# A change to a kernel

A Trainium2 kernel in Tile for eight cores. Each change is traced through the code before it is run; then its result is given, and at the end why.

## The inputs

From the reference program:

~~~python
kernel_name = 'mk_seq_postln_d1_jaxref_r8_cc7ee3'
~~~

The reference program's inputs, by name, type and shape, before any split over the cores:

~~~text
L0_attn_x: bfloat16 [4, 1024, 128]
L0_attn_Wq: bfloat16 [128, 128]
L0_attn_bq: bfloat16 [128]
L0_attn_Wk: bfloat16 [128, 128]
L0_attn_bk: bfloat16 [128]
L0_attn_Wv: bfloat16 [128, 128]
L0_attn_bv: bfloat16 [128]
L0_attn_Wo: bfloat16 [128, 128]
L0_attn_bo: bfloat16 [128]
L0_attn_phase_modulators: bfloat16 [16, 16]
L0_attn_interference_weights: bfloat16 [16]
L0_ffn_router_w: bfloat16 [128, 9]
L0_ffn_router_b: bfloat16 [9]
L0_ffn_w1: bfloat16 [8, 128, 512]
L0_ffn_w2: bfloat16 [8, 512, 128]
~~~

## The kernel

This version passes the check below. Parts that the changes do not touch are left out, as marked.

~~~python
import math
import ml_dtypes
import numpy as np
from concourse import bass, mybir
N_CORES = 8
H, W, D = 16, 16, 8
E_DIM = 128
SEQ, QN = 1024, 512
KT = SEQ // 128
QC = QN // 128
J = 3
NE, F = 8, 512
EPS = 1e-5
LOG2E = 1.0 / math.log(2.0)
T_SCALE = LOG2E / math.sqrt(D) * 256.0
MAGIC = 12582912.0
TWO_PI = 2.0 * math.pi
TWO_PI_HI = 6.28125
PI_HI = 3.140625
KERR = 2.7e-18 * 1000000.0
LIMIT = (100.0 * 256.0 / T_SCALE) ** 2
VS = 32 * H
BF = mybir.dt.bfloat16
# ... lines 24 to 27 left out
ALU = mybir.AluOpType
ACT = mybir.ActivationFunctionType
AX = mybir.AxisListType
NT = 2 * H
PA_BUFS, UD_BUFS, UP_BUFS, NZ_BUFS, NM_BUFS = 4, 6, 3, 12, 3
GROUPS = ((0, 8), (8, 16), (16, 24), (24, 28), (28, 30), (30, 32))
def grp(T):
    return next(g for g in GROUPS if g[0] <= T < g[1])
def n_chunks(g):
    return 2 if g[1] - g[0] == 8 else 4
def slots(T):
    n_act = 4 if T % 5 == 2 else 3
    gd = T % 4
    order = [(gd + k) % 4 for k in range(4)]
    lin = [(g, 0) for g in order] + [(g, 1) for g in order[:4 - n_act]]
    act = [(g, 1) for g in order[4 - n_act:]]
    if n_act == 3:
        a, b, c = order[1:]
        seq = [(gd, 0, 0), (a, 0, 0), (gd, 0, 1), (b, 0, 0), (c, 0, 0), (gd, 0, 2), (a, 0, 1), (gd, 1, 0), (b, 0, 1), (c, 0, 1),
               (gd, 1, 1), (a, 0, 2), (gd, 1, 2), (b, 0, 2), (c, 0, 2)]
    else:
        seq = [(g, 0, j) for j in range(J) for g in order]
    assert len(seq) == J * len(lin)
    return [(T, g, i, j) for g, i, j in seq], [(T, g, i, 0) for g, i in act]
def plan():
    STEP, DT, LAT = 0.265, 0.02, 0.25
    lin, act, need = [], [], {}
    for T in range(NT):
# ... lines 56 to 63 left out
    ops = []
    free = dict(PE=0.0, ACT=0.5, DVE=0.6, POOL=0.0)
    done = {}
    queue = {g: [] for g in range(4)}
    cur = {g: None for g in range(4)}
    bufs = dict(ACT=PA_BUFS, DVE=UD_BUFS, POOL=UP_BUFS)
    owner, sc_free, rel = {}, [0.0, 0.0], []
    score_n, evac_n, full_prev = 0, 0, False
    norm_q, rb_out, wo_q, wo_cnt = [], [], [], 0
    nz_free, nm_free = NZ_BUFS, NM_BUFS
    pre = dict(PE=[], ACT=[], DVE=[], POOL=[])
    for hv in range(2):
        pre["PE"].append((("vproj", hv), 1.7, 0.8 + 1.7 * hv, None, False))
    for hv, j in ((0, 0), (1, 0), (0, 1), (1, 1), (0, 2), (1, 2)):
        pre["DVE"].append((("vscale", hv, j), 1.15, 0.0, ("vproj", hv), False))
    for n in range(12):
        pre["PE"].append((("proj", n), 0.25, 6.0 + 1.2 * n, None, True))
        pre["ACT"].append((("hi", n), 0.5, 0.0, ("proj", n), False))
        if n < 9:
            pre["DVE"].append((("lo", n), 0.66, 0.0, ("hi", n), False))
        else:
            pre["PE"].append((("nrm", n), 0.3, 0.0, ("hi", n), False))
    for eng, key, dur, dep in (("DVE", ("chk", 0), 0.5, ("nrm", 11)), ("PE", ("chk", 1), 0.5, ("chk", 0)),
                               ("DVE", ("chk", 2), 0.7, ("chk", 1)), ("PE", ("chk", 3), 0.1, ("chk", 2)),
                               ("DVE", ("chk", 4), 0.3, ("chk", 3))):
        pre[eng].append((key, dur, 0.0, dep, False))
    nz_done, zc_done, norm_n = 0, 0, 0
    t = 0.0
    def have(key, lat=LAT):
        return key in done and done[key] + lat <= t
    def run(eng, dur, op, key=None):
        ops.append((t, len(ops), op))
        free[eng] = t + dur
        if key:
            done[key] = t + dur
    while wo_cnt < NT:
        for r in [r for r in rel if r[0] <= t]:
            rel.remove(r)
            bufs[r[1]] += 1
        for eng in pre:
            if free[eng] <= t and pre[eng]:
                key, dur, t0, dep, sc = pre[eng][0]
                if t >= t0 and (dep is None or have(dep)):
                    ok = [x for x in sc_free if x <= t] if sc else [0]
                    if ok:
                        if sc:
                            sc_free.remove(ok[0])
                        pre[eng].pop(0)
                        run(eng, dur, key, key)
                        if key[0] == "lo" or (key[0] == "hi" and key[1] >= 9):
# ... lines 114 to 135 left out
        if free["DVE"] <= t:
# ... lines 137 to 140 left out
            elif rb_out and have(("rb", rb_out[0])) and nm_free:
                T = rb_out.pop(0)
# ... lines 143 to 147 left out
        for eng, dur in (("DVE", 1.2), ("POOL", 3.65)):
# ... lines 149 to 157 left out
        if free["PE"] <= t:
# ... lines 159 to 171 left out
            elif norm_q and sc_ok and have(("recip", grp(norm_q[0])[0])) and (
                    len(rb_out) == 0 and (t - done.get(("norm", norm_q[0] - 1), 0) > 5 or nz_free < 3 or score_n == 4 * H)):
                T = norm_q.pop(0)
# ... lines 175 to 178 left out
            elif wo_q and have(("norm", wo_q[0])):
                T = wo_q.pop(0)
# ... lines 181 to 184 left out
            else:
                mms = []
                for g in range(4):
# ... lines 188 to 193 left out
                    if cur[g]:
                        k, kt = cur[g]
                        T = k[0]
# ... lines 197 to 217 left out
    ident = np.eye(128, dtype=np.float32)
    sel = np.zeros((128, 248), np.float32)
# ... lines 220 to 227 left out
    tab = np.concatenate([sel, blk, seliw.reshape(128, -1)], 1)
# ... lines 229 to 231 left out
def input_shard_spec():
    return {"L0_attn_x": (("core_a", "core_b"), None, None)}
def kernel(tc, ins, outs):
# ... lines 235 to 242 left out
    def row(name):
        return ins[name][:].rearrange("(o n) -> o n", o=1)
    half = nc.sync.partition_id() % 2
    with tc.sbuf_pool(name="const", bufs=1) as cp, \
# ... lines 247 to 249 left out
        wp = wp_cm.__enter__()
        sp_cm = tc.sbuf_pool(name="setup", bufs=1)
        sp = sp_cm.__enter__()
        xk = sp.tile([128, KT, E_DIM], BF, name="xk")
        ident = sp.tile([128, 128], BF, name="ident")
        pmb = sp.tile([128, W * H], BF, name="pmb")
        wraw = sp.tile([128, 3, 128], BF, name="wraw")
        braw = sp.tile([1, 3, 128], BF, name="braw")
        mask = cp.tile([128, 2], F32, name="mask")
        tab = sp.tile([128, tab_np.shape[1]], BF, name="tab")
        identf = cp.tile([128, 128], F32, name="identf")
        iw16 = sp.tile([16, 1], BF, name="iw16")
        bo = cp.tile([1, 128], BF, name="bo")
        xq = cp.tile([128, QC, E_DIM], BF, name="xq")
        rw = cp.tile([128, NE + 1], BF, name="rw")
        rb = cp.tile([1, NE + 1], BF, name="rb")
        nc.sync.dma_start(out=xk[:].rearrange("p (u c) e -> p u (c e)", u=2), in_=x[0].rearrange("(u p c) e -> p u (c e)", u=2, p=128))
        nc.scalar.dma_start(out=pmb[:], in_=ins["L0_attn_phase_modulators"][:, :].rearrange("w h -> (w h)").partition_broadcast(128))
        nc.sync.dma_start(out=ident[:], in_=ident_d[:, :])
        nc.scalar.dma_start(out=wraw[:, 0, :], in_=ins["L0_attn_Wq"][:, :])
        nc.sync.dma_start(out=wraw[:, 1, :], in_=ins["L0_attn_Wk"][:, :])
        nc.sync.dma_start(out=braw[:, 0, :], in_=row("L0_attn_bq"))
        nc.sync.dma_start(out=braw[:, 1, :], in_=row("L0_attn_bk"))
        nc.sync.dma_start(out=mask[:], in_=mask_d[:, :])
        nc.sync.dma_start(out=wraw[:, 2, :], in_=ins["L0_attn_Wv"][:, :])
        nc.sync.dma_start(out=braw[:, 2, :], in_=row("L0_attn_bv"))
        nc.sync.dma_start(out=tab[:], in_=tab_d[:, :])
        nc.sync.dma_start(out=identf[:], in_=identf_d[:, :])
        nc.sync.dma_start(out=iw16[:], in_=ins["L0_attn_interference_weights"][:].rearrange("(n o) -> n o", o=1))
        nc.sync.dma_start(out=bo[:], in_=row("L0_attn_bo"))
        nc.sync.dma_start(out=xq[:], in_=x[0, bass.ds(half * QN, QN), :].rearrange("(p c) e -> p c e", p=128))
        nc.sync.dma_start(out=rw[:], in_=ins["L0_ffn_router_w"][:, :])
        nc.sync.dma_start(out=rb[:], in_=row("L0_ffn_router_b"))
        woe = cp.tile([128, H, 128], BF, name="woe")
        wo_v = ins["L0_attn_Wo"][:, :].rearrange("(h d) e -> d h e", d=D)
        ENGINES = {mybir.EngineType.PE, mybir.EngineType.Activation, mybir.EngineType.DVE, mybir.EngineType.Pool}
        scratch = sp.tile([128, 1], F32, name="scratch")
        ones = cp.tile([1, 128], BF, name="ones")
        wpad = sp.tile([128, 2, 16, 4, 8], BF, name="wpad")
        bpad = sp.tile([1, 2, 16, 4, 8], BF, name="bpad")
        vst = cp.tile([128, J * KT * VS + 16], BF, name="vst")
        c2 = sp.tile([128, W * H], F32, name="c2")
        kk = sp.tile([128, W * H], F32, name="kk")
        cexp = cp.tile([128, W * H], F32, name="cexp")
        cdve = cp.tile([128, W * H], F32, name="cdve")
        xkT = sp.tile([128, SEQ], BF, name="xkT")
        bcol = cp.tile([128, 10], F32, name="bcol")
        mbc = cp.tile([128, 8], F32, name="mbc")
        QT = [cp.tile([128, QN], BF, name=f"QT{i}") for i in range(4)]
        KTt = [cp.tile([128, SEQ], BF, name=f"KT{i}") for i in range(4)]
        projs, his, sqs = {}, {}, {}
        half_pe = nc.tensor.partition_id() % 2
        xq_cols = xkT[:, bass.ds(half_pe * QN, QN)]
        def vblk(j, k0, k1, lo, hi):
            return vst[:, 16 + (j * KT + k0) * VS:16 + (j * KT + k1) * VS].rearrange("p (a m) -> p a m", m=32)[:, :, lo:hi]
        def wblk(n, i):
            return wpad[:, n, 4 * i:4 * i + 4].rearrange("p g r d -> p (g r d)")
        def pad_heads(eng, dst, src, n, h0, h1):
            eng.tensor_copy(dst[:, n, h0:h1], src[:, n, D * h0:D * h1].rearrange("p (h d) -> p h d", d=D).unsqueeze(2).to_broadcast([src.shape[0], h1 - h0, 4, D]))
        def emit_proj(n):
            if n < 9:
# ... lines 311 to 315 left out
            if n == 9:
                nps = pp.tile([128, 2], F32, name="nbp", tag="zc", bufs=1)
                for k in range(2):
                    nc.tensor.matmul(nps[:, k:k + 1], lhsT=braw[:, k, :], rhs=ones[:, 0:1], start=True, stop=True)
                nc.scalar.copy(bcol[:, 8:10], nps[:])
            projs[n] = pp.tile([128, 512], F32, name="pj", tag="sc", bufs=2)
            nc.tensor.matmul(projs[n][:], lhsT=w_, rhs=xq_cols if m == 0 else xkT[:, 512 * cc:512 * cc + 512], start=True, stop=True)
        def split_hi(ps, m, i):
            hi_t = sp.tile([128, 512], BF, name="hi_t", bufs=2)
            nc.scalar.activation(hi_t[:], ps, ACT.Identity, bias=mbc[:, 4 * m + i:4 * m + i + 1], scale=mask[:, m:m + 1])
            return hi_t
        def split_lo(dst, ps, hi_t, m, i):
            nc.vector.scalar_tensor_tensor(dst, ps, bcol[:, 4 * m + i:4 * m + i + 1], hi_t[:], op0=ALU.add, op1=ALU.add)
        def emit_hi(n):
            if n < 9:
                i, m = n // 3 + 1, min(n % 3, 1)
                his[n] = split_hi(projs[n][:], m, i)
            else:
                m = min(n - 9, 1)
                sqs[n] = sp.tile([128, 512], BF, name="sq", bufs=2)
                nc.scalar.activation(sqs[n][:], projs[n][:], ACT.Square, bias=bcol[:, 8 + m:9 + m])
        def emit_lo(n):
            i, m, cc = n // 3 + 1, min(n % 3, 1), max(n % 3 - 1, 0)
            dst = QT[i][:] if m == 0 else KTt[i][:, 512 * cc:512 * cc + 512]
            split_lo(dst, projs[n][:], his[n], m, i)
        with tc.manual_schedule(engines=ENGINES):
            nc.gpsimd.memset(vst[:, J * KT * VS:], 0.0)
            nc.gpsimd.memset(vst[:, 12 * VS:24 * VS].rearrange("p (a m) -> p a m", m=32)[:, :, 0:16], 0.0)
            pad_heads(nc.gpsimd, wpad, wraw, 0, 0, 4)
            pad_heads(nc.gpsimd, wpad, wraw, 1, 0, 4)
            for j in range(J):
                nc.gpsimd.memset(vblk(j, 0, KT, 8, 9), scales[j])
            for n in range(2):
                pad_heads(nc.gpsimd, wpad, wraw, n, 4, 16)
            nc.vector.memset(ones[:], 1.0)
            nc.vector.memset(scratch[:], 0.0)
            nc.scalar.activation(scratch[:], scratch[:], ACT.Sin)
            nc.vector.memset(vst[:, 0:12 * VS].rearrange("p (a m) -> p a m", m=32)[:, :, 0:16], 0.0)
            nc.vector.tensor_scalar(kk[:], pmb[:], 1.0 / math.pi, MAGIC, op0=ALU.mult, op1=ALU.add)
            nc.vector.tensor_scalar(kk[:], kk[:], MAGIC, None, op0=ALU.subtract)
            nc.vector.scalar_tensor_tensor(c2[:], kk[:], -PI_HI, pmb[:], op0=ALU.mult, op1=ALU.add)
            nc.vector.scalar_tensor_tensor(c2[:], kk[:], -(math.pi - PI_HI), c2[:], op0=ALU.mult, op1=ALU.add)
            nc.vector.tensor_scalar(c2[:], c2[:], 3.1415925, -3.1415925, op0=ALU.min, op1=ALU.max)
            for hv in range(2):
                tp = pp.tile([128, 512], BF, name="tp", tag="pv", bufs=2)
                for c in range(4):
                    nc.tensor.transpose(tp[:, 128 * c:128 * c + 128], xk[:, 4 * hv + c, :], ident[:])
                if hv == 1:
                    for n in range(2):
                        pad_heads(nc.vector, bpad, braw, n, 0, 16)
                (nc.scalar.copy if hv == 0 else nc.vector.tensor_copy)(xkT[:, 512 * hv:512 * hv + 512], tp[:])
            bps = pp.tile([128, 10], F32, name="bps", tag="wo", bufs=1)
            for n in range(2):
                for i in range(4):
                    nc.tensor.matmul(bps[:, 4 * n + i:4 * n + i + 1], lhsT=bpad[:, n, 4 * i:4 * i + 4].rearrange("p g r d -> p (g r d)"), rhs=ones[:, 0:1], start=True, stop=True)
            nc.vector.tensor_copy(bcol[:, 0:8], bps[:, 0:8])
            for n in range(2):
                nc.vector.tensor_scalar(mbc[:, 4 * n:4 * n + 4], bcol[:, 4 * n:4 * n + 4], mask[:, n:n + 1], None, op0=ALU.mult)
            nc.scalar.activation(c2[:], c2[:], ACT.Sin)
            blocks = []
            for m, cc, tag, bufs in ((0, 0, "zc", 1), (1, 0, "pv", 2), (1, 1, "pv", 2)):
                ps = pp.tile([128, 512], F32, name="pj0", tag=tag, bufs=bufs)
                nc.tensor.matmul(ps[:], lhsT=wblk(m, 0), rhs=xkT[:, 512 * cc:512 * cc + 512] if m else xq_cols, start=True, stop=True)
                blocks.append((KTt[0][:, 512 * cc:512 * cc + 512] if m else QT[0][:], ps, split_hi(ps[:], m, 0), m))
            nc.scalar.activation(scratch[:], scratch[:], ACT.Exp)
            nc.vector.tensor_tensor(c2[:], c2[:], c2[:], op=ALU.mult)
            for dst, ps, hi_t, m in blocks:
                split_lo(dst, ps[:], hi_t, m, 0)
            nc.vector.tensor_scalar(cdve[:], c2[:], -0.5, 0.5, op0=ALU.mult, op1=ALU.add)
            nc.vector.tensor_scalar(cexp[:], c2[:], -math.log(2.0) / 256.0, math.log(2.0) / 256.0, op0=ALU.mult, op1=ALU.add)
        vps = {}
        def emit_vproj(hv):
            vps[hv] = ps = pp.tile([128, 512], F32, name="pv0", tag="wo" if hv == 0 else "zc", bufs=1)
            for c in range(4):
                kt = 4 * hv + c
                nc.tensor.matmul(ps[:, 128 * c:128 * c + 128], lhsT=xkT[:, 128 * kt:128 * kt + 128], rhs=wraw[:, 2, :], start=True, stop=False)
                nc.tensor.matmul(ps[:, 128 * c:128 * c + 128], lhsT=ones[:], rhs=braw[:, 2, :], start=False, stop=True)
        def emit_vscale(hv, j):
            src = vps[hv][:].rearrange("p (a d) -> p a d", d=D)
            hi_v, lo_v = vblk(j, 4 * hv, 4 * hv + 4, 0, 7), vblk(j, 4 * hv, 4 * hv + 4, 9, 16)
            nc.vector.tensor_scalar(vblk(j, 4 * hv, 4 * hv + 4, 0, 8), src, scales[j], None, op0=ALU.mult)
            nc.vector.scalar_tensor_tensor(lo_v, src[:, :, 0:7], scales[j], hi_v, op0=ALU.mult, op1=ALU.subtract)
        sel = cp.tile([128, 248], F32R, name="sel")
        selb = cp.tile([128, 16, 128], F32R, name="selb")
        iwc = cp.tile([128, 2], F32, name="iwc")
        rwf = cp.tile([128, NE + 1], F32, name="rwf")
        flag = cp.tile([1, 1], I32, name="flag")
        chk = {}
        def emit_nrm(n):
            if n == 9:
                chk["np"] = pp.tile([128, KT + QC, H], F32, name="nps", tag="zc", bufs=1)
            for c in range(4):
                nc.tensor.matmul(chk["np"][:, 4 * (n - 9) + c, :], lhsT=sqs[n][:, 128 * c:128 * c + 128], rhs=tab[:, 248:264], start=True, stop=True)
        def emit_chk(k):
            if k == 0:
                chk["nm"] = sp.tile([128, 2, H], F32, name="nm")
                for n, (a, b) in enumerate(((0, QC), (QC, QC + KT))):
                    nc.vector.tensor_reduce(chk["nm"][:, n, :], chk["np"][:, a:b, :].rearrange("p c h -> p h c"), axis=AX.X, op=ALU.max)
            elif k == 1:
                chk["nmp"] = pp.tile([16, 2, 128], F32, name="nmp", tag="zc", bufs=1)
                for n in range(2):
                    nc.tensor.transpose(chk["nmp"][:, n, :], chk["nm"][:, n, :], identf[:])
            elif k == 2:
                nmx = sp.tile([16, 2], F32, name="nmx")
                chk["pr"] = sp.tile([16, 1], F32, name="nprod")
                nc.vector.tensor_reduce(nmx[:], chk["nmp"][:], axis=AX.X, op=ALU.max)
                nc.vector.tensor_tensor(chk["pr"][:], nmx[:, 0:1], nmx[:, 1:2], op=ALU.mult)
            elif k == 3:
                chk["pt"] = pp.tile([1, 16], F32, name="npt", tag="zc", bufs=1)
                nc.tensor.transpose(chk["pt"][:], chk["pr"][:], identf[0:16, 0:16])
                chk["iw"] = pp.tile([128, 2], F32, name="iwp", tag="zc", bufs=1)
                for par in range(2):
                    nc.tensor.matmul(chk["iw"][:, par:par + 1], lhsT=tab[0:16, 264 + 128 * par:392 + 128 * par], rhs=iw16[:], start=True, stop=True)
            else:
                nmax = sp.tile([1, 1], F32, name="nmax")
                nc.vector.tensor_reduce(nmax[:], chk["pt"][:], axis=AX.X, op=ALU.max)
                nc.vector.tensor_scalar(flag[:], nmax[:], LIMIT, None, op0=ALU.is_le)
                nc.vector.tensor_scalar(flag[:], flag[:], -1.0, 1.0, op0=ALU.mult, op1=ALU.add)
                nc.vector.tensor_copy(iwc[:], chk["iw"][:])
                nc.gpsimd.tensor_copy(sel[:], tab[:, 0:248])
                nc.gpsimd.tensor_copy(selb[:].rearrange("p v (s m) -> p (v s) m", m=16), ident[:].unsqueeze(2).to_broadcast([128, 128, 16]))
                nc.gpsimd.memset(woe[:], 0.0)
                nc.gpsimd.tensor_copy(rwf[:], rw[:])
                for s in range(8):
                    nc.sync.dma_start(out=woe[16 * s:16 * s + 8, :, :], in_=wo_v)
                    nc.sync.dma_start(out=woe[16 * s + 9:16 * s + 16, :, :], in_=wo_v[0:7])
        t16s, scs, tiles, pvs, nzs, zcs, rs, rbps, nms = {}, {}, {}, {}, {}, {}, {}, {}, {}
        pools = {}
        def col_of(T, g, i):
            w, h = 4 * (2 * (T % 2) + i) + g, T // 2
            return slice(w * H + h, w * H + h + 1)
        def emit_score(h, c):
            i, g = h // 4, h % 4
            if c == 0:
                t16s[h] = tp16.tile([128, SEQ * QN // 128], I16, name="t16", bufs=2)
            ps = scs[h, c] = pp.tile([128, 1024], F32, name="sc", tag="sc", bufs=2)
            for b in range(2):
                kt = 2 * c + b
                nc.tensor.matmul(ps[:, 512 * b:512 * b + 512], lhsT=KTt[i][32 * g:32 * g + 24, 128 * kt:128 * kt + 128],
                                 rhs=QT[i][32 * g:32 * g + 24, :], start=True, stop=True)
        def emit_evac(h, c):
            nc.scalar.activation(t16s[h][:, 1024 * c:1024 * c + 1024], scs[h, c][:], ACT.Copy, scale=T_SCALE)
        def emit_act_exp(key):
            T, g, i, j = key
            tiles[key] = pt = wp.tile([128, SEQ * QN // 128], BF, name="pa", bufs=PA_BUFS)
            nc.scalar.activation(pt[:], t16s[T // 2][:], ACT.Exp, scale=cexp[:, col_of(T, g, i)])
        def emit_lin_exp(key, on_pool):
            T, g, i, j = key
            if on_pool:
                ut = wp.tile([128, SEQ * QN // 128], I16, name="up", bufs=UP_BUFS)
            else:
                ut = wp.tile([128, SEQ * QN // 128], I16, name="ud", bufs=UD_BUFS)
            tiles[key] = ut.bitcast(BF)
            (nc.gpsimd if on_pool else nc.vector).tensor_scalar(
                ut[:], t16s[T // 2][:], cdve[:, col_of(T, g, i)], 16256.0 + 128.0 * shifts[j], op0=ALU.mult, op1=ALU.add)
        def emit_pv(mms):
            for (T, g, i, j), kt, first, last in mms:
                if T not in pvs:
                    pvs[T] = pp.tile([128, QN], F32, name="pv", tag="pv", bufs=2)
                base = (j * KT + kt) * VS + 32 * (T // 2) + (16 if i == 0 else 0)
                nc.tensor.matmul(pvs[T][32 * g:32 * g + 32, :], lhsT=vst[:, base:base + 32],
                                 rhs=tiles[T, g, i, j][:, 512 * kt:512 * kt + 512], start=first, stop=last)
        def emit_nz(T):
            if T == 0:
                sp_cm.__exit__(None, None, None)
                pools["cm"] = tc.sbuf_pool(name="norm", bufs=1, reuse_waits="tile")
                pools["nz"] = pools["cm"].__enter__()
            nzs[T] = pools["nz"].tile([128, QN], F32R, name="nz", bufs=NZ_BUFS)
            nc.scalar.copy(nzs[T][:], pvs[T][:])
        def emit_zc(T):
            a, b = grp(T)
            n, nch = b - a, n_chunks((a, b))
            cw, rows = QN // nch, 128 // nch
            if T == a:
                zcs[a] = pp.tile([128, cw], F32, name="zc", tag="zc", bufs=1)
            offs = [rows * c + 8 * tl for c in range(nch) for tl in range(T - a, rows // 8, n)]
            for k, off in enumerate(offs):
                c = off // rows
                nc.tensor.matmul(zcs[a][:], lhsT=sel[:, 120 - off:248 - off], rhs=nzs[T][:, cw * c:cw * c + cw],
                                 start=(T == a and k == 0), stop=(T == b - 1 and k == len(offs) - 1))
        def emit_recip(a):
            cw = QN // n_chunks(grp(a))
            rs[a] = pools["nz"].tile([128, cw], F32R, name="r", bufs=2)
            with nc.allow_low_precision(reason="float32r holds what the matmul reads"):
                nc.vector.reciprocal(rs[a][:], zcs[a][:])
        def emit_rb(T):
            a, b = grp(T)
            nch = n_chunks((a, b))
            cw, rows = QN // nch, 128 // nch
            rbps[T] = pp.tile([128, QN], F32, name="rbp", tag="sc", bufs=2)
            for c in range(nch):
                nc.tensor.matmul(rbps[T][:, cw * c:cw * c + cw], lhsT=selb[:, rows * c // 8 + T - a, :], rhs=rs[a][:], start=True, stop=True)
        def emit_norm(T):
            nms[T] = pools["nz"].tile([128, QN], BF, name="nm", bufs=NM_BUFS)
            nc.vector.scalar_tensor_tensor(nms[T][:], nzs[T][:].bitcast(F32), iwc[:, T % 2:T % 2 + 1], rbps[T][:], op0=ALU.mult, op1=ALU.mult)
        def emit_wo(T, last):
            if "wo" not in pools:
                pools["wo"] = pp.tile([128, QC, E_DIM], F32, name="wo", tag="wo", bufs=1)
                for c in range(QC):
                    nc.tensor.matmul(pools["wo"][:, c, :], lhsT=ones[:], rhs=bo[:], start=(c == 0), stop=False)
            wo = pools["wo"]
            for c in range(QC):
                nc.tensor.matmul(wo[:, c, :], lhsT=nms[T][:, 128 * c:128 * c + 128], rhs=woe[:, T // 2, :],
                                 start=False, stop=last and c == QC - 1)
# ... lines 520 to 522 left out
        res = cp.tile([128, QC, E_DIM], F32, name="res")
# ... lines 524 to 526 left out
        w1 = tp16.tile([128, NE, F], BF, name="w1", tag="t16", bufs=2)
        w2 = tp16.tile([128, NE, 4, E_DIM], BF, name="w2", tag="t16", bufs=2)
# ... lines 529 to 535 left out
        with tc.If(unsafe, preferred_fallthrough_block=False):
            with tc.sbuf_pool(name="redo", bufs=1) as fp:
                att = fp.tile([128, H, QC, D], F32, name="att")
                iwr = fp.tile([128, W], BF, name="iwr")
                iwf = fp.tile([128, W], F32, name="iwf")
                wof = fp.tile([128, E_DIM], BF, name="wof")
                bof = fp.tile([128, E_DIM], BF, name="bof")
# ... lines 543 to 552 left out
                with tc.For_i(0, H * QC, 1) as n:
                    qh = fp.tile([24, 128], BF, name="qh")
                    kh = fp.tile([24, SEQ], BF, name="kh")
                    nc.sync.dma_start(out=qh[:], in_=qd[bass.ds(n * 32, 24), :])
                    nc.sync.dma_start(out=kh[:], in_=kd[bass.ds((n // QC) * 32, 24), :])
                    acc = fp.tile([128, SEQ], F32, name="facc")
                    s0 = fp.tile([128, SEQ], F32, name="fs0")
                    sps = pp.tile([128, 1024], F32, name="fsc", tag="sc", bufs=2)
# ... lines 561 to 564 left out
                    with tc.For_i(0, W, 1) as w:
                        s_ = fp.tile([128, SEQ], F32, name="fs")
                        z_ = fp.tile([128, SEQ], F32, name="fz")
                        n_ = fp.tile([128, SEQ], F32, name="fn")
                        cw = fp.tile([128, 1], F32, name="fcw")
                        nmx_ = fp.tile([128, 1], F32, name="fm")
                        sm_ = fp.tile([128, 1], F32, name="fsum")
# ... lines 572 to 589 left out
                    op_ = pp.tile([128, D], F32, name="fo", tag="zc", bufs=1)
                    pt_ = fp.tile([128, SEQ], BF, name="fp")
                    for hv in range(2):
                        tps = pp.tile([128, 512], F32, name="ft", tag="pv", bufs=2)
# ... lines 594 to 600 left out
                tps = pp.tile([128, 512], F32, name="ft2", tag="pv", bufs=2)
                fat = fp.tile([128, 512], BF, name="fat")
                attc = fp.tile([128, QC, E_DIM], F32, name="attc")
                nc.vector.tensor_copy(attc[:].rearrange("p c (h d) -> p c h d", h=H), att[:].rearrange("p h c d -> p c h d"))
                for c in range(QC):
                    nc.tensor.transpose(tps[:, 128 * c:128 * c + 128], attc[:, c, :], identf[:])
                nc.vector.tensor_copy(fat[:], tps[:])
                rps = pp.tile([128, QC, E_DIM], F32, name="fr", tag="zc", bufs=1)
                for c in range(QC):
                    nc.tensor.matmul(rps[:, c, :], lhsT=fat[:, 128 * c:128 * c + 128], rhs=wof[:], start=True, stop=True)
                nc.vector.tensor_tensor(res[:], xq[:], bof[:].unsqueeze(1).to_broadcast([128, QC, E_DIM]), op=ALU.add)
                nc.vector.tensor_tensor(res[:], res[:], rps[:], op=ALU.add)
        with tc.sbuf_pool(name="tail", bufs=1, reuse_waits="tile") as wp:
            st = wp.tile([128, 2, QC, 6], F32, name="st")
            mv = wp.tile([128, 2, QC, 2], F32, name="mv")
            std = wp.tile([128, 2, QC], F32, name="std")
            rstd = wp.tile([128, 2, QC], F32, name="rstd")
            mhalf = wp.tile([128, QC], F32, name="mhalf")
            epst = wp.tile([128, 1], F32, name="epst")
            onesf = wp.tile([1, 128], F32, name="onesf")
            rbf = wp.tile([1, NE + 1], F32, name="rbf")
            dummy = wp.tile([1, 1], F32, name="dummy")
            x1 = wp.tile([128, QC, E_DIM], F32, name="x1")
            x1T = wp.tile([128, QN], BF, name="x1T")
            x1Tf = wp.tile([128, QN], F32, name="x1Tf")
            pr = wp.tile([128, QC, NE + 1], F32, name="pr")
            den = wp.tile([128, QC, NE + 1], F32, name="den")
            sm = wp.tile([128, QC], F32, name="sm")
            top = wp.tile([128, QC, 8], F32, name="top")
            lgs = wp.tile([128, QC, NE + 1], F32, name="lgs")
            rest = wp.tile([128, QC, NE + 1], F32, name="rest")
            gate = wp.tile([128, QC, NE + 1], F32, name="gate")
            gx = wp.tile([128, QC], F32, name="gx")
            acc = wp.tile([128, QC, E_DIM], F32, name="acc")
            mine = wp.tile([128, 2, 2 * E_DIM], BF, name="mine")
            every = wp.tile([128, 2, N_CORES, 2 * E_DIM], BF, name="every")
            hps, hts, yps = {}, {}, {}
            def layernorm(n, dst, src, c0, c1, on_pool=False):
                for c in range(c0, c1):
                    nc.vector.bn_stats(st[:, n, c, :], src[:, c, :])
                for c in range(c0, c1):
                    nc.vector.bn_aggr(mv[:, n, c, :], st[:, n, c, :])
                if on_pool:
                    nc.gpsimd.tensor_scalar(std[:, n, c0:c1], mv[:, n, c0:c1, 1], EPS, 1.0, op0=ALU.add, op1=ALU.mult)
                    nc.gpsimd.tensor_tensor(rstd[:, n, c0:c1], std[:, n, c0:c1], mhalf[:, c0:c1], op=ALU.pow)
                else:
                    nc.scalar.activation(std[:, n, c0:c1], mv[:, n, c0:c1, 1], ACT.Sqrt, bias=epst[:])
                    nc.vector.reciprocal(rstd[:, n, c0:c1], std[:, n, c0:c1])
                for c in range(c0, c1):
                    nc.vector.tensor_scalar(dst(c), src[:, c, :], mv[:, n, c, 0:1], rstd[:, n, c:c + 1], op0=ALU.subtract, op1=ALU.mult)
            def touch(func):
                nc.scalar.activation(dummy[:], dummy[:], func)
            def transposes(v):
                tps = pp.tile([128, 256], F32, name="tpf", tag="pv", bufs=2)
                for c in range(2):
                    nc.tensor.transpose(tps[:, 128 * c:128 * c + 128], x1[:, 2 * v + c, :], identf[:])
                nc.scalar.copy(x1T[:, 256 * v:256 * v + 256], tps[:])
                nc.vector.tensor_copy(x1Tf[:, 256 * v:256 * v + 256], tps[:])
            def ffn_up(v, e):
                hps[v, e] = pp.tile([128, 1024], F32, name="hp", tag="sc", bufs=2)
                for f in range(4):
                    nc.tensor.matmul(hps[v, e][:, 256 * f:256 * f + 256], lhsT=w1[:, e, 128 * f:128 * f + 128], rhs=x1T[:, 256 * v:256 * v + 256], start=True, stop=True)
            def ffn_gelu(v, e):
                hts[v, e] = wp.tile([128, 4, 256], BF, name="hT", bufs=4)
                nc.scalar.activation(hts[v, e][:].rearrange("p f n -> p (f n)"), hps[v, e][:], ACT.Gelu)
            def ffn_down(v, e):
                yps[v, e] = pp.tile([128, 2, E_DIM], F32, name="yp", tag=("pv", "pv", "wo")[e % 3], bufs=(2, 2, 1)[e % 3])
                for c in range(2):
                    for f in range(4):
                        nc.tensor.matmul(yps[v, e][:, c, :], lhsT=hts[v, e][:, f, 128 * c:128 * c + 128], rhs=w2[:, e, f, :], start=(f == 0), stop=(f == 3))
            def ffn_acc(v, e):
                for c in range(2 * v, 2 * v + 2):
                    nc.vector.scalar_tensor_tensor(acc[:, c, :], yps[v, e][:, c - 2 * v, :], gate[:, c, e:e + 1], acc[:, c, :], op0=ALU.mult, op1=ALU.add)
            def wide(t):
                return t.unsqueeze(2).to_broadcast([128, QC, NE + 1])
            with tc.manual_schedule(engines={mybir.EngineType.PE, mybir.EngineType.Activation, mybir.EngineType.DVE}):
                nc.vector.memset(epst[:], EPS)
                nc.vector.memset(dummy[:], 1.0)
                nc.gpsimd.memset(onesf[:], 1.0)
                nc.gpsimd.memset(mhalf[:], -0.5)
                nc.gpsimd.tensor_copy(rbf[:], rb[:])
                touch(ACT.Sqrt)
                lg = pp.tile([128, QC, NE + 1], F32, name="lg", tag="zc", bufs=1)
                for c in range(QC):
                    nc.tensor.matmul(lg[:, c, :], lhsT=onesf[:], rhs=rbf[:], start=(c == 0), stop=False)
                layernorm(0, lambda c: x1[:, c, :], res, 0, QC)
                touch(ACT.Gelu)
                transposes(0)
# ... lines 689 to 691 left out
                ffn_up(0, 1)
                ffn_gelu(0, 1)
                for c in range(QC):
                    nc.tensor.matmul(lg[:, c, :], lhsT=x1Tf[:, 128 * c:128 * c + 128], rhs=rwf[:], start=False, stop=(c == QC - 1))
                nc.vector.tensor_copy(lgs[:], lg[:])
                for c in range(QC):
                    nc.vector.max(out=top[:, c, :], in_=lgs[:, c, :])
                nc.vector.tensor_tensor(pr[:], lgs[:], wide(top[:, :, 0]), op=ALU.subtract)
                nc.scalar.activation(pr[:], pr[:], ACT.Tanh, scale=0.5)
                nc.vector.memset(top[:, :, 2:8], 3.0e38)
                for c in range(QC):
                    nc.vector.match_replace(out=rest[:, c, :], in_to_replace=top[:, c, :], in_values=lgs[:, c, :], imm_value=-3.0e38)
                nc.vector.tensor_tensor(rest[:], rest[:], lgs[:], op=ALU.is_equal)
                nc.vector.tensor_scalar(rest[:], rest[:], -1.0, 1.0, op0=ALU.mult, op1=ALU.add)
                nc.vector.tensor_scalar(den[:], pr[:], -1.0, 1.0, op0=ALU.mult, op1=ALU.add)
                nc.vector.reciprocal(den[:], den[:])
                nc.vector.scalar_tensor_tensor(pr[:], pr[:], 1.0, den[:], op0=ALU.add, op1=ALU.mult)
                nc.vector.tensor_reduce(sm[:], pr[:], axis=AX.X, op=ALU.add)
                nc.vector.tensor_tensor(pr[:], pr[:], rest[:], op=ALU.mult)
                nc.vector.reciprocal(sm[:], sm[:])
                nc.vector.tensor_tensor(gate[:], pr[:], wide(sm[:]), op=ALU.mult)
                nc.vector.tensor_scalar(gx[:], gate[:, :, NE], 1.0, None, op0=ALU.add)
                for c in range(QC):
                    nc.vector.tensor_scalar(acc[:, c, :], x1[:, c, :], gx[:, c:c + 1], None, op0=ALU.mult)
                steps = [(v, e) for v in range(2) for e in range(NE)]
                for k, (v, e) in enumerate(steps):
                    if 2 <= k + 1 < len(steps):
# ... lines 719 to 735 left out
~~~

## The check

Each version is built for the chip and then run in the instruction-level simulator with its race detector on. The run must end, and the outputs must be finite and agree with the reference within bounds. A version can fail by a data race, a semaphore race, a deadlock, NaN or inf, wrong values, a read of memory that it has not written, or a refusal by the build. The simulator fills memory that was never written with NaN and refuses most reads of bytes that still belong to an earlier tile. Tile gives a tile its slot at its first write; tiles of one tag take their slots in the order in which the code first writes them, while other ready work may be reordered; a deadlock over slots is found when the kernel is built. The race detector takes semaphore waits and drains, with what follows from them, as order. Queue order serves between TensorE's matmuls and transposes, except in the row-tile case below; on another engine it does not order a compute instruction's write after an earlier compute instruction's read, whatever the distance. It also counts as data races, when nothing orders them, two engines on one PSUM bank and 32-partition quadrant, reads included; two matmuls from different row tiles of one tiling mode into one bank and quadrant; and two Pool instructions in which different Q7 cores both read or both write the same 16 partitions, the cores being counted from each operand's start partition. A wait on an engine's compute instruction covers its earlier compute instructions. Most reads of SBUF or PSUM bytes last written under another tensor's name are refused, padding included.

## Change 1, to the kernel above

~~~diff
--- before.py
+++ after.py
@@ -30,7 +30,7 @@
 AX = mybir.AxisListType
 NT = 2 * H
 PA_BUFS, UD_BUFS, UP_BUFS, NZ_BUFS, NM_BUFS = 4, 6, 3, 12, 3
-GROUPS = ((0, 8), (8, 16), (16, 24), (24, 28), (28, 30), (30, 32))
+GROUPS = ((0, 8), (8, 16), (16, 24), (24, 28), (28, 30), (30, 31), (31, 32))
 def grp(T):
     return next(g for g in GROUPS if g[0] <= T < g[1])
 def n_chunks(g):
@@ -76,17 +76,15 @@
         pre["PE"].append((("vproj", hv), 1.7, 0.8 + 1.7 * hv, None, False))
     for hv, j in ((0, 0), (1, 0), (0, 1), (1, 1), (0, 2), (1, 2)):
         pre["DVE"].append((("vscale", hv, j), 1.15, 0.0, ("vproj", hv), False))
-    for n in range(12):
-        pre["PE"].append((("proj", n), 0.25, 6.0 + 1.2 * n, None, True))
+    for k, n in enumerate((9, 10, 11, 0, 1, 2, 3, 4, 5, 6, 7, 8)):
+        pre["PE"].append((("proj", n), 0.25, 4.0 + 1.2 * k, None, True))
         pre["ACT"].append((("hi", n), 0.5, 0.0, ("proj", n), False))
         if n < 9:
             pre["DVE"].append((("lo", n), 0.66, 0.0, ("hi", n), False))
         else:
-            pre["PE"].append((("nrm", n), 0.3, 0.0, ("hi", n), False))
-    for eng, key, dur, dep in (("DVE", ("chk", 0), 0.5, ("nrm", 11)), ("PE", ("chk", 1), 0.5, ("chk", 0)),
-                               ("DVE", ("chk", 2), 0.7, ("chk", 1)), ("PE", ("chk", 3), 0.1, ("chk", 2)),
-                               ("DVE", ("chk", 4), 0.3, ("chk", 3))):
-        pre[eng].append((key, dur, 0.0, dep, False))
+            pre["PE"].append((("nrm", n), 0.15, 0.0, ("hi", n), False))
+        if n < 5:
+            pre["PE" if n % 2 else "DVE"].append((("chk", n), 0.5, 0.0, ("chk", n - 1) if n else ("nrm", 11), False))
     nz_done, zc_done, norm_n = 0, 0, 0
     t = 0.0
     def have(key, lat=LAT):
@@ -284,6 +282,9 @@
         wo_v = ins["L0_attn_Wo"][:, :].rearrange("(h d) e -> d h e", d=D)
         ENGINES = {mybir.EngineType.PE, mybir.EngineType.Activation, mybir.EngineType.DVE, mybir.EngineType.Pool}
         scratch = sp.tile([128, 1], F32, name="scratch")
+        sel = cp.tile([128, 248], F32R, name="sel")
+        selb = cp.tile([128, 16, 128], F32R, name="selb")
+        fill = cp.tile([1, 2, 128], BF, name="fill")
         ones = cp.tile([1, 128], BF, name="ones")
         wpad = sp.tile([128, 2, 16, 4, 8], BF, name="wpad")
         bpad = sp.tile([1, 2, 16, 4, 8], BF, name="bpad")
@@ -338,7 +339,14 @@
             i, m, cc = n // 3 + 1, min(n % 3, 1), max(n % 3 - 1, 0)
             dst = QT[i][:] if m == 0 else KTt[i][:, 512 * cc:512 * cc + 512]
             split_lo(dst, projs[n][:], his[n], m, i)
+        warm = cp.tile([128, 512], BF, name="warm")
+        def keep_busy(n, tag, bufs):
+            ps = pp.tile([128, 512], F32, name="warmp", tag=tag, bufs=bufs)
+            for _ in range(n):
+                nc.tensor.matmul(ps[:], lhsT=warm[:, 0:128], rhs=warm[:], start=True, stop=True)
         with tc.manual_schedule(engines=ENGINES):
+            nc.vector.memset(warm[:], 0.0)
+            keep_busy(8, "zc", 1)
             nc.gpsimd.memset(vst[:, J * KT * VS:], 0.0)
             nc.gpsimd.memset(vst[:, 12 * VS:24 * VS].rearrange("p (a m) -> p a m", m=32)[:, :, 0:16], 0.0)
             pad_heads(nc.gpsimd, wpad, wraw, 0, 0, 4)
@@ -347,6 +355,12 @@
                 nc.gpsimd.memset(vblk(j, 0, KT, 8, 9), scales[j])
             for n in range(2):
                 pad_heads(nc.gpsimd, wpad, wraw, n, 4, 16)
+            nc.gpsimd.tensor_copy(selb[:].rearrange("p v (s m) -> p (v s) m", m=16), ident[:].unsqueeze(2).to_broadcast([128, 128, 16]))
+            nc.gpsimd.tensor_copy(sel[:], tab[:, 0:248])
+            nc.gpsimd.memset(fill[:], 1.0)
+            for n in range(2):
+                nc.gpsimd.memset(fill[:, n, :].rearrange("p (c r) -> p c r", c=4)[:, :, 0:8 * n + 8], 0.0)
+            nc.gpsimd.memset(woe[:], 0.0)
             nc.vector.memset(ones[:], 1.0)
             nc.vector.memset(scratch[:], 0.0)
             nc.scalar.activation(scratch[:], scratch[:], ACT.Sin)
@@ -383,6 +397,9 @@
                 split_lo(dst, ps[:], hi_t, m, 0)
             nc.vector.tensor_scalar(cdve[:], c2[:], -0.5, 0.5, op0=ALU.mult, op1=ALU.add)
             nc.vector.tensor_scalar(cexp[:], c2[:], -math.log(2.0) / 256.0, math.log(2.0) / 256.0, op0=ALU.mult, op1=ALU.add)
+        for s in range(8):
+            nc.sync.dma_start(out=woe[16 * s:16 * s + 8, :, :], in_=wo_v)
+            nc.sync.dma_start(out=woe[16 * s + 9:16 * s + 16, :, :], in_=wo_v[0:7])
         vps = {}
         def emit_vproj(hv):
             vps[hv] = ps = pp.tile([128, 512], F32, name="pv0", tag="wo" if hv == 0 else "zc", bufs=1)
@@ -395,10 +412,7 @@
             hi_v, lo_v = vblk(j, 4 * hv, 4 * hv + 4, 0, 7), vblk(j, 4 * hv, 4 * hv + 4, 9, 16)
             nc.vector.tensor_scalar(vblk(j, 4 * hv, 4 * hv + 4, 0, 8), src, scales[j], None, op0=ALU.mult)
             nc.vector.scalar_tensor_tensor(lo_v, src[:, :, 0:7], scales[j], hi_v, op0=ALU.mult, op1=ALU.subtract)
-        sel = cp.tile([128, 248], F32R, name="sel")
-        selb = cp.tile([128, 16, 128], F32R, name="selb")
         iwc = cp.tile([128, 2], F32, name="iwc")
-        rwf = cp.tile([128, NE + 1], F32, name="rwf")
         flag = cp.tile([1, 1], I32, name="flag")
         chk = {}
         def emit_nrm(n):
@@ -432,13 +446,6 @@
                 nc.vector.tensor_scalar(flag[:], nmax[:], LIMIT, None, op0=ALU.is_le)
                 nc.vector.tensor_scalar(flag[:], flag[:], -1.0, 1.0, op0=ALU.mult, op1=ALU.add)
                 nc.vector.tensor_copy(iwc[:], chk["iw"][:])
-                nc.gpsimd.tensor_copy(sel[:], tab[:, 0:248])
-                nc.gpsimd.tensor_copy(selb[:].rearrange("p v (s m) -> p (v s) m", m=16), ident[:].unsqueeze(2).to_broadcast([128, 128, 16]))
-                nc.gpsimd.memset(woe[:], 0.0)
-                nc.gpsimd.tensor_copy(rwf[:], rw[:])
-                for s in range(8):
-                    nc.sync.dma_start(out=woe[16 * s:16 * s + 8, :, :], in_=wo_v)
-                    nc.sync.dma_start(out=woe[16 * s + 9:16 * s + 16, :, :], in_=wo_v[0:7])
         t16s, scs, tiles, pvs, nzs, zcs, rs, rbps, nms = {}, {}, {}, {}, {}, {}, {}, {}, {}
         pools = {}
         def col_of(T, g, i):
@@ -488,11 +495,12 @@
             cw, rows = QN // nch, 128 // nch
             if T == a:
                 zcs[a] = pp.tile([128, cw], F32, name="zc", tag="zc", bufs=1)
-            offs = [rows * c + 8 * tl for c in range(nch) for tl in range(T - a, rows // 8, n)]
-            for k, off in enumerate(offs):
-                c = off // rows
+                if 8 * n < rows:
+                    nc.tensor.matmul(zcs[a][:], lhsT=fill[:, n - 1, :], rhs=ones[:], start=True, stop=False)
+            for c in range(nch):
+                off = rows * c + 8 * (T - a)
                 nc.tensor.matmul(zcs[a][:], lhsT=sel[:, 120 - off:248 - off], rhs=nzs[T][:, cw * c:cw * c + cw],
-                                 start=(T == a and k == 0), stop=(T == b - 1 and k == len(offs) - 1))
+                                 start=(T == a and c == 0 and 8 * n == rows), stop=(T == b - 1 and c == nch - 1))
         def emit_recip(a):
             cw = QN // n_chunks(grp(a))
             rs[a] = pools["nz"].tile([128, cw], F32R, name="r", bufs=2)
@@ -617,12 +625,10 @@
             rstd = wp.tile([128, 2, QC], F32, name="rstd")
             mhalf = wp.tile([128, QC], F32, name="mhalf")
             epst = wp.tile([128, 1], F32, name="epst")
-            onesf = wp.tile([1, 128], F32, name="onesf")
-            rbf = wp.tile([1, NE + 1], F32, name="rbf")
             dummy = wp.tile([1, 1], F32, name="dummy")
             x1 = wp.tile([128, QC, E_DIM], F32, name="x1")
             x1T = wp.tile([128, QN], BF, name="x1T")
-            x1Tf = wp.tile([128, QN], F32, name="x1Tf")
+            x1L = wp.tile([128, QN], BF, name="x1L")
             pr = wp.tile([128, QC, NE + 1], F32, name="pr")
             den = wp.tile([128, QC, NE + 1], F32, name="den")
             sm = wp.tile([128, QC], F32, name="sm")
@@ -655,7 +661,7 @@
                 for c in range(2):
                     nc.tensor.transpose(tps[:, 128 * c:128 * c + 128], x1[:, 2 * v + c, :], identf[:])
                 nc.scalar.copy(x1T[:, 256 * v:256 * v + 256], tps[:])
-                nc.vector.tensor_copy(x1Tf[:, 256 * v:256 * v + 256], tps[:])
+                nc.vector.tensor_tensor(x1L[:, 256 * v:256 * v + 256], tps[:], x1T[:, 256 * v:256 * v + 256], op=ALU.subtract)
             def ffn_up(v, e):
                 hps[v, e] = pp.tile([128, 1024], F32, name="hp", tag="sc", bufs=2)
                 for f in range(4):
@@ -676,13 +682,12 @@
             with tc.manual_schedule(engines={mybir.EngineType.PE, mybir.EngineType.Activation, mybir.EngineType.DVE}):
                 nc.vector.memset(epst[:], EPS)
                 nc.vector.memset(dummy[:], 1.0)
-                nc.gpsimd.memset(onesf[:], 1.0)
                 nc.gpsimd.memset(mhalf[:], -0.5)
-                nc.gpsimd.tensor_copy(rbf[:], rb[:])
                 touch(ACT.Sqrt)
                 lg = pp.tile([128, QC, NE + 1], F32, name="lg", tag="zc", bufs=1)
                 for c in range(QC):
-                    nc.tensor.matmul(lg[:, c, :], lhsT=onesf[:], rhs=rbf[:], start=(c == 0), stop=False)
+                    nc.tensor.matmul(lg[:, c, :], lhsT=ones[:], rhs=rb[:], start=(c == 0), stop=False)
+                keep_busy(18, "pv", 2)
                 layernorm(0, lambda c: x1[:, c, :], res, 0, QC)
                 touch(ACT.Gelu)
                 transposes(0)
@@ -692,7 +697,8 @@
                 ffn_up(0, 1)
                 ffn_gelu(0, 1)
                 for c in range(QC):
-                    nc.tensor.matmul(lg[:, c, :], lhsT=x1Tf[:, 128 * c:128 * c + 128], rhs=rwf[:], start=False, stop=(c == QC - 1))
+                    for k, part in enumerate((x1T, x1L)):
+                        nc.tensor.matmul(lg[:, c, :], lhsT=part[:, 128 * c:128 * c + 128], rhs=rw[:], start=False, stop=(c == QC - 1 and k == 1))
                 nc.vector.tensor_copy(lgs[:], lg[:])
                 for c in range(QC):
                     nc.vector.max(out=top[:, c, :], in_=lgs[:, c, :])
~~~

### Trace

Step 1, the diff in order.
- `GROUPS`: the last group splits into (30, 31) and (31, 32).
- `plan()`: proj order becomes 9, 10, 11, 0..8, starting at 4.0; the `chk` ops are interleaved by `if n < 5`.
- `sel`, `selb` are allocated earlier; `fill` [1, 2, 128] is new.
- `warm` and `keep_busy` add PSUM tiles with tags "zc" and "pv".
- Pool work for `sel`, `selb`, `fill` and the `woe` memset moves into the setup block; the `woe` DMAs follow that block.
- `rwf`, and the Pool and DMA work in `emit_chk(4)`, leave.
- `emit_zc`: duplicate matmuls are replaced by a `fill` matmul.
- Tail: `onesf`, `rbf`, `x1Tf` leave; `x1L` arrives; the router runs in bf16 in two parts, after `keep_busy(18, "pv", 2)`.

Step 2, groups and `fill`. For sizes 4, 2 and 1, `n_chunks` gives 4, so cw = 128 and rows = 32. Size 1: 8 < 32, `fill[:, 0, :]` has zeros in rows 0..7 of each 32 and ones in 8..31; the sel matmuls fill rows 32c..32c+7. Size 2: zeros in 0..15, filled by tl = 0 and 1. Size 4: 32 = 32, no fill, and `start` falls on c = 0 of T = a. Size 8: nch = 2, rows = 64 = 8*8, no fill. Every row is nonzero before `reciprocal`, so the zero entries of `selb` meet finite values. The fill matmul has K = 1, output [128, 128], and carries `start=True`; the others add. Values hold.

Step 3, `fill` and its writers. `nc.gpsimd.memset(fill[:], 1.0)` then two partial memsets write partition 0 only, all on the same Q7 core; Tile orders overlapping writes. Reads come later on PE. `ones` is written by the Vector memset before. Closed.

Step 4, `sel`, `selb`, `woe`. Sources `tab` and `ident` arrive by DMA and Tile makes the Pool copies wait. The `woe` DMAs write after the whole-tile memset, a tracked write after write. Rows 16s+8 stay zero from the memset. Closed.

Step 5, `keep_busy`. `warm` is written whole by `nc.vector.memset(warm[:], 0.0)` before the matmuls. The eight matmuls write one "zc" tile that nobody reads; its release depends on PE alone. The later "zc" user `pj0` is also written by PE. In the tail, the "pv" tile is likewise only written. `warm` is in `cp`, so it lives on. Closed.

Step 6, the router. `x1L` = `tps` minus `x1T`, one PSUM input and one SBUF input on Vector, legal. Scalar and Vector both read `tps`, but Vector now also needs `x1T`, which orders it after the Scalar copy. `rw` and `rb` are bf16 from DMA. The sum of the hi and lo parts keeps about 16 bits of x1. Closed.

Step 7, early proj 9. `nbp` takes "zc" (one slot), held by `vps[1]` until `("vscale", 1, 2)` has read it. At t near 4 the PE op precedes that vscale in plan order. Can this lock? The vscales need only vproj 0 and 1, ahead of proj 9 on PE, and `lo` 0 stands behind them on DVE. PE waits and DVE advances. It closes.

Step 8, the `chk` chain by queue. By the loop, each n appends proj, then hi, lo, then chk:
- PE: proj 9, nrm 9, proj 10, nrm 10, proj 11, nrm 11, proj 0, proj 1, chk 1, proj 2, proj 3, chk 3, proj 4, proj 5, ...
- DVE: six vscales, lo 0, chk 0, lo 1, lo 2, chk 2, lo 3, lo 4, chk 4, lo 5, ...
Only `pre[eng][0]` is ever issued, so these are the orders that the plan emits, whatever the times. chk 0: `nm` reads `np`, after nrm 11. chk 1: `nmp` on "zc" waits for `np`, read by chk 0, which is behind lo 0; lo 0 needs proj 0, ahead of chk 1 on PE. Fine. chk 3's first tile `pt` waits for `nmp`, read by chk 2 behind lo 2, which needs proj 2, ahead of chk 3. Fine.

Step 9, inside chk 3. Two tiles share the one "zc" slot: `chk["pt"] = pp.tile([1, 16], F32, name="npt", tag="zc", bufs=1)` and then `chk["iw"] = pp.tile([128, 2], F32, name="iwp", tag="zc", bufs=1)`. The first `iw` matmul needs `pt` released. What reads `pt`? Only `nc.vector.tensor_reduce(nmax[:], chk["pt"][:], ...)` in chk 4. So PE, in the middle of chk 3, waits for the start of chk 4 on DVE.

Step 10, what stands before chk 4 on DVE. For n = 4 the loop appends `("lo", 4)` and only then `("chk", 4)`. `emit_lo(4)` reads `projs[4][:]` and `his[4]`; `his[4]` comes from ACT reading `projs[4]`; `projs[4]` is written by proj 4 on PE, behind chk 3. The cycle: `iw` matmul (PE) → nmax reduce (DVE, chk 4) → lo 4 (DVE queue order) → proj 4 → `iw` matmul (PE queue order). In the plan's model chk 3 is one op of 0.5 with no slot for "zc", so it sees nothing.

Step 11, did the earlier order have it? There chk 3 and chk 4 came after every proj and lo in the lists; nothing in DVE's list between chk 2 and chk 4 needed a later proj. The new interleaving creates the cycle.

Step 12, does anything break it? The lines that run the plan (524 to 526) are left out, so whether they hold each engine to the plan's order is not printed; the setup and tail blocks use `tc.manual_schedule` over PE, and the plan's queue order has a purpose only if it is kept. Free reordering could let proj 4 pass chk 3.

Step 13, other late places. `rs` has two slots: `r` for group 31 reuses that of group 28, released by rb 28 and rb 29. Since `score_n == 4 * H` lifts the norm throttle near the end, these should be issued before pv 31 ends; the deciding lines are left out.

Step 14, weighing. No data error, bad value or unwritten read was found. The cycle of step 10 depends on no timing once queues keep plan order, and a slot cycle shows when the kernel is built. The forecast is a deadlock over the "zc" slot, with the left-out driver lines as the remaining doubt.

Verdict before the run: it deadlocks (chance of passing: 10 in 100).

### Result

The version deadlocked.

~~~text
concourse.bass_interp.DeadlockException: Deadlock detected!
Tile iwp_553 (needed by I-554, InstMatmult from kernel.py::442) is waiting for a slot of tag 'zc' of pool 'ps' (bufs=1); all of that tag's slots are held by npt_551.
Tile up_621 (needed by I-622, InstTensorScalarPtr from kernel.py::476) is waiting for a slot of tag 'up' (without tag= or offset=, a tile's tag is its name) of pool 'work' (bufs=3); all of that tag's slots are held by up_458, up_515, up_563.
If the tiles on a line above must be live at the same time, raise bufs= for their tag or give some of them another tag.
Core 0, ins I-555, InstMatmult from kernel.py::442 deadlocked waiting for instruction I-554, InstMatmult from kernel.py::442 to start in instruction I-555
Core 0, ins I-559, InstMatmult from kernel.py::323 deadlocked waiting for instruction I-555, InstMatmult from kernel.py::442 to start in instruction I-559
Core 0, ins I-560, InstMatmult from kernel.py::483 deadlocked waiting for instruction I-559, InstMatmult from kernel.py::323 to start in instruction I-560
Core 0, ins I-561, InstMatmult from kernel.py::483 deadlocked waiting for instruction I-560, InstMatmult from kernel.py::483 to start in instruction I-561
Core 0, ins I-562, InstMatmult from kernel.py::483 deadlocked waiting for instruction I-560, InstMatmult from kernel.py::483 to start in instruction I-562
Core 0, ins I-566, InstMatmult from kernel.py::483 deadlocked waiting for instruction I-565, InstMatmult from kernels/tile_own_2
~~~

## Trying a fix

Steps 9 and 10 found it: iwp_553, needed by I-554, waits for the one "zc" slot held by npt_551, and I-559, line 323, waits behind I-555. The message is cut. Both results need one shared tile, so PE finishes chk 3 without chk 4.

~~~diff
--- before.py
+++ after.py
@@ -436,7 +436,8 @@
                 nc.vector.tensor_tensor(chk["pr"][:], nmx[:, 0:1], nmx[:, 1:2], op=ALU.mult)
             elif k == 3:
-                chk["pt"] = pp.tile([1, 16], F32, name="npt", tag="zc", bufs=1)
+                both = pp.tile([128, 18], F32, name="npt", tag="zc", bufs=1)
+                chk["pt"] = both[0:1, 0:16]
                 nc.tensor.transpose(chk["pt"][:], chk["pr"][:], identf[0:16, 0:16])
-                chk["iw"] = pp.tile([128, 2], F32, name="iwp", tag="zc", bufs=1)
+                chk["iw"] = both[:, 16:18]
                 for par in range(2):
                     nc.tensor.matmul(chk["iw"][:, par:par + 1], lhsT=tab[0:16, 264 + 128 * par:392 + 128 * par], rhs=iw16[:], start=True, stop=True)
~~~

The shared tile waits only for nmp, which chk 2 reads ahead of lo 3. Its 72 bytes per partition fit one bank. The transpose and both iw matmuls are complete with start=True and write disjoint columns, so clearing bits loses no data; all start at row 0. The risk is a later fault hidden by this one, such as slots of "r" or "zc" around the split last groups. Chance of passing: 77 in 100.

The patched version passed the check.

The run confirms that chk 3 now completes with one "zc" slot, and no fault at the split groups appeared; the patched version was not run on a chip. The patch cures the fault and gives up no part of the change. "Both results need one shared tile" is too strong: appending chk 4 ahead of lo 4 in DVE's list would also break the ring, untested. No second such place is printed.

## Why change 1 failed

The rule comes from the message and the code: with bufs=1, the first write to a second tile of a tag waits for the release of the first, which needs the first tile's last reader.

Both tiles stood in the kernel before the change. There every chk came after all twelve proj and nine lo entries, so nothing in DVE's list between chk 2 and chk 4 needed PE work behind chk 3.

On a chip. The build stops while the instructions are being ordered, so no program exists and nothing reaches a chip.

The trace in hindsight. The forecast was right; steps 9 and 10 decided it. Step 12 left open whether engines keep the plan's order; the PE chain in the message settles that for PE. The visible lines do not show DVE's part, which comes from the lists in `plan()`. The wait on tag 'up' was likely a follow-on, and it is gone in the patched version.

Step 7's early proj 9 stays in the patched version, which passed. Step 13 rested on left-out lines and was a guess; the patched version keeps the same `rs` code, and no deadlock arises there.

To carry over. When work is interleaved into per-engine lists, find for each new tile of a tag the reader that frees the slot it reuses, and see whether that reader now stands behind work needing a later instruction of the waiting engine. An op that takes two tiles of a single-slot tag is the case here.
